# A change to a kernel

A Trainium2 kernel in raw Bass. Each change is traced through the code before it is run; then its result is given, and at the end why.

## The inputs

From the reference program:

~~~python
kernel_name = 'mk_dlrm_tower_d1_rec_r8_1ddd2b'
~~~

The reference program's inputs, by name, type and shape:

~~~text
dense_ctx: float32 [512, 16]
ids: int32 [512, 39]
tbl_0: float32 [1000, 16]
tbl_1: float32 [1250, 16]
tbl_2: float32 [1250, 16]
tbl_3: float32 [12500, 16]
tbl_4: float32 [125000, 16]
tbl_5: float32 [12500, 16]
tbl_6: float32 [1250, 16]
tbl_7: float32 [125000, 16]
tbl_8: float32 [1250, 16]
tbl_9: float32 [12500, 16]
tbl_10: float32 [1000, 16]
tbl_11: float32 [12500, 16]
tbl_12: float32 [1250, 16]
tbl_13: float32 [12500, 16]
tbl_14: float32 [1250, 16]
tbl_15: float32 [12500, 16]
tbl_16: float32 [125000, 16]
tbl_17: float32 [12500, 16]
tbl_18: float32 [125000, 16]
tbl_19: float32 [12500, 16]
tbl_20: float32 [125000, 16]
tbl_21: float32 [1000, 16]
tbl_22: float32 [12500, 16]
tbl_23: float32 [12500, 16]
tbl_24: float32 [1250, 16]
tbl_25: float32 [1000, 16]
tbl_26: float32 [125000, 16]
tbl_27: float32 [1250, 16]
tbl_28: float32 [125000, 16]
tbl_29: float32 [12500, 16]
tbl_30: float32 [1000, 16]
tbl_31: float32 [1250, 16]
tbl_32: float32 [1000, 16]
tbl_33: float32 [1250, 16]
tbl_34: float32 [125000, 16]
tbl_35: float32 [1000, 16]
tbl_36: float32 [1000, 16]
tbl_37: float32 [1250, 16]
tbl_38: float32 [1250, 16]
W_top1: float32 [400, 512]
b_top1: float32 [512]
W_top2: float32 [512, 256]
b_top2: float32 [256]
W_top3: float32 [256, 1]
L0_rec_f0: float32 [1521, 128]
L0_rec_f1: float32 [4992, 128]
L0_rec_f2: float32 [4992, 128]
~~~

## The kernel

This version passes the check below. Parts that the changes do not touch are left out, as marked.

~~~python
import concourse.bass as bass
from concourse import mybir
from contextlib import ExitStack
F0, D, MAPS = 39, 16, 128
B, CB, SB = 512, 32, 8
CHUNKS = B // CB
COLS = CB * D
SUBS = CB // SB
BT, PER_BT = 128, 128 // CB
PAIR, PAIRS = 2 * CB, B // (2 * CB)
PARTS = 3
FQ, XQ = (F0 + 3) // 4, 32
FH, XH = 2 * FQ, 2 * XQ
SHIFTS = (F0 + 1) // 2
T0 = (SHIFTS + 2) // 3
T0_ROWS = [min(3, SHIFTS - 3 * t) * F0 for t in range(T0)]
FG = (F0 + 3) // 4
GG = MAPS // 32
H1, H2 = 512, 256
GROUPS = 5
HALVES = SUBS * GROUPS
V_FIELDS = [(8 * i, 8 * i + 4) for i in range(GROUPS)]
A_FIELDS = [(8 * i + 4, min(8 * i + 8, F0)) for i in range(GROUPS)]
LAST_A = A_FIELDS[-1][1] - A_FIELDS[-1][0]
MACS = 1 + 4 * (GROUPS - 2)
SCALED = GROUPS + 1
TAIL = 5
W1_PIECES = [(0, 4), (4, 8), (8, 10)]
GATHER_AT, GATHER_STEPS = 3, 21
PACED_FROM, PACED_BY = 5, 0.6
SHIFT_BUFS = 4
Z0_AT = (2, 4, 7, 9, 12, 14, 15)
X1_AT = tuple(h + 1 for h in Z0_AT)
X1_HI_AT, X1_LO_AT, SUM0_AT = 17, 18, 19
XC_AT = 13
OUT2_AT = range(11, 27)
H1_AT, H1_ACT_AT = range(27, 27 + H1 // 128), 31
H2_AT, H2_ACT_AT = range(32, 32 + H2 // 128), 34
Y_AT = 35
S_AT = ((1, 4, 6, 9), (10, 12, 14, 17), (2, 6, 11, 17), (2, 6, 11, 17))
SPLIT_AT = (5, 8, 10, 13)
FIRST_SPLIT_AT = (11, 12, 13, 14)
X0_TURN_AT = (15, 17)
SEL_A = 0
SEL_B = SEL_A + 3 * F0
SEL_F = SEL_B + T0 * 3 * F0
SEL_3 = SEL_F + FG * 128
IDB = SEL_3 + F0 + 1
SEL_COLS = IDB + 128
def s_at(k):
    return [[h + i for h in S_AT[k % PER_BT]] for i in range(2)]
def mac_count(tile, i, j):
    return MACS * tile + (1 if i == 0 else 1 + 4 * (i - 1) + j + 1)
def shifts_in(n):
    return sum(T0_ROWS[m % T0] // F0 for m in range(n % SHIFT_BUFS, n + 1, SHIFT_BUFS))
SHIFTS_IN_BLOCK = PER_BT * SHIFTS // SHIFT_BUFS
def group_before(tile, i, back):
    return (tile, i - back) if i >= back else (tile - 1, i - back + GROUPS)
def dlrm_tower(nc, dense_t, ids, table_rows, first_ids, first_table_rows, tables, w0a, w0b, w1, w2, wt1, wt1d,
               wt2, wt3, bt1, bt2, sel, eye_mask, x1_dram, y):
    fp32, bf16, f32r, i32 = mybir.dt.float32, mybir.dt.bfloat16, mybir.dt.float32r, mybir.dt.int32
    ALU, ACT, AX = mybir.AluOpType, mybir.ActivationFunctionType, mybir.AxisListType
    with ExitStack() as ctx:
        def sb(name, shape, dt=fp32):
            return ctx.enter_context(nc.sbuf_tensor(name, shape, dt))
        def bank(name):
            return ctx.enter_context(nc.psum_tensor(name, [128, 512], fp32))
        def sem(name):
            return ctx.enter_context(nc.semaphore(name))
        sel_sb = sb("sel_sb", [128, SEL_COLS], bf16)
        sel_a = sel_sb[:, SEL_A:SEL_A + 3 * F0]
        eye_sb = sb("eye_sb", [128, 128 + SB])
        mask = eye_sb[:, 128:128 + SB]
        w0_sb = sb("w0_sb", [3 * F0, T0, MAPS])
        w1_hi = sb("w1_hi", [128, 4 * FG, MAPS], f32r)
        w1_lo = sb("w1_lo", [128, 4 * FG, MAPS], f32r)
        w2_sb = sb("w2_sb", [128, F0, MAPS])
        wt1_sb = sb("wt1_sb", [128, 3, H1])
        wt1d_sb = sb("wt1d_sb", [D, H1])
        wt2_sb = sb("wt2_sb", [128, H1 // 128, H2])
        wt3_sb = sb("wt3_sb", [128, H2 // 128])
        bt1_sb = sb("bt1_sb", [128, H1 // 128])
        bt2_sb = sb("bt2_sb", [128, H2 // 128])
        dense_sb = sb("dense_sb", [D, B])
# ... lines 85 to 97 left out
        z0_sb = sb("z0_sb", [3 * F0, 2, COLS])
# ... lines 99 to 101 left out
        x1_lo = sb("x1_lo", [128, 2, COLS], f32r)
        scaled = sb("scaled", [128, 2, SCALED, 4, MAPS])
        sums = sb("sums", [128, 2, 4, MAPS])
        pace = sb("pace", [128, 1, FH], i32)
        x2t = sb("x2t", [128, 2, SUBS, MAPS])
        diag_sb = sb("diag_sb", [128, 2, SB, F0 + 1])
        s_sb = sb("s_sb", [128, 4 * FG, BT])
        out0 = sb("out0", [128, B])
        out2 = sb("out2", [128, BT])
        h1_sb = sb("h1_sb", [128, H1 // 128, BT])
        h2_sb = sb("h2_sb", [128, H2 // 128, BT])
        y_sb = sb("y_sb", [1, B])
        v_ps = [bank("v_ps0"), bank("v_ps1")]
        a_ps = [bank("a_ps0"), bank("a_ps1")]
        pair_ps = bank("pair_ps")
        x1_ps = bank("x1_ps")
        turn_ps = bank("turn_ps")
        s_ps = bank("s_ps")
        first_banks = [pair_ps, s_ps]
        w1_banks = v_ps + a_ps
        eye_in = sem("eye_in")
        consts_in = sem("consts_in")
        first_ids_in = sem("first_ids_in")
        ids_in = sem("ids_in")
        w0_in = sem("w0_in")
        w1_in = [sem(f"w1_in{p}") for p in range(len(W1_PIECES))]
        late_in = sem("late_in")
        first_ids_moved = sem("first_ids_moved")
        first_in = [sem("first_in0"), sem("first_in1")]
        first_step = sem("first_step")
# ... lines 132 to 139 left out
        x0c_ready = sem("x0c_ready")
# ... lines 141 to 143 left out
        w1_lo_ready = sem("w1_lo_ready")
        pads_ready = sem("pads_ready")
        a_done = sem("a_done")
        a_ready = sem("a_ready")
        pair_done = sem("pair_done")
        b_in = [sem(f"b_in{b}") for b in range(SHIFT_BUFS)]
        z0_ready = sem("z0_ready")
        x1_step = sem("x1_step")
        x1_hi_ready = sem("x1_hi_ready")
        x1_lo_ready = sem("x1_lo_ready")
        sum0_done = sem("sum0_done")
        v_done = sem("v_done")
        a_group_done = sem("a_group_done")
        macs = sem("macs")
        scaled_ready = sem("scaled_ready")
        tail_step = sem("tail_step")
        x2t_ready = sem("x2t_ready")
        diag_ready = sem("diag_ready")
        s_done = sem("s_done")
        s_ready = sem("s_ready")
        out2_done = sem("out2_done")
        out2_ready = sem("out2_ready")
        h1_done = sem("h1_done")
        h1_ready = sem("h1_ready")
        h2_done = sem("h2_done")
        h2_ready = sem("h2_ready")
        y_done = sem("y_done")
        y_ready = sem("y_ready")
        y_stored = sem("y_stored")
        def parts_of(e, part):
            return e[:, :, :].rearrange("p d (u r) -> p d u r", u=2)[:, :, :, FQ * part:min(FQ * (part + 1), XQ)]
        LATE = 8
        def exists(t, k):
            return not isinstance(t, int) or 0 <= 4 * t + k < CHUNKS
        def slots(eng, one, first=None):
            one(0, -2)
            if first:
# ... lines 181 to 187 left out
            for k in range(1, PER_BT + 1):
                one(B // BT - 1, k)
            one(B // BT, 1)
        def mlp_step(t, k, h):
            if k == PER_BT:
                return t, h
            if k == 1 and (not isinstance(t, int) or t > 0):
                return t - 1, HALVES + h
            return None, None
        def tile_of(t, k, s):
            return SUBS * 4 * t + SUBS * k + s
        block = ctx.enter_context(nc.Block())
        @block.sync
        def _(sp):
            sp.dma_start(first_ids_sb[:, :, :], first_ids).then_inc(first_ids_in, 16)
            sp.dma_start(first_table_rows_sb[:, :, :], first_table_rows).then_inc(first_ids_in, 16)
            sp.dma_start(eye_sb[:, :], eye_mask).then_inc(eye_in, 16)
            for p, (lo, hi) in enumerate(W1_PIECES[0:2]):
                sp.dma_start(s_sb[:, GG * lo:GG * hi, :], w1[:, GG * lo:GG * hi, :]).then_inc(w1_in[p], 16)
            sp.dma_start(sel_sb[:, 0:SEL_F], sel.bitcast(bf16)[:, 0:SEL_F]).then_inc(consts_in, 16)
            sp.dma_start(sel_sb[:, SEL_3:SEL_COLS], sel.bitcast(bf16)[:, SEL_3:SEL_COLS]).then_inc(consts_in, 16)
# ... lines 209 to 212 left out
            lo, hi = W1_PIECES[2]
            sp.dma_start(s_sb[:, GG * lo:GG * hi, :], w1[:, GG * lo:GG * hi, :]).then_inc(w1_in[2], 16)
            sp.wait_ge(first_in[1], 16 * FQ)
            sp.dma_start(w2_sb[:, :, :], w2).then_inc(late_in, 16)
            sp.dma_start(wt1_sb[:, :, :], wt1).then_inc(late_in, 16)
            sp.dma_start(wt1d_sb[:, :], wt1d).then_inc(late_in, 16)
            sp.dma_start(wt2_sb[:, :, :], wt2).then_inc(late_in, 16)
            sp.dma_start(wt3_sb[:, :], wt3).then_inc(late_in, 16)
            sp.dma_start(bt1_sb[:, :], bt1).then_inc(late_in, 16)
            sp.dma_start(bt2_sb[:, :], bt2).then_inc(late_in, 16)
            sp.dma_start(dense_sb[:, :], dense_t).then_inc(late_in, 16)
            def slot(t, k):
                if k < 0 or not exists(t, k + 1):
                    return
                for q, rows in enumerate(T0_ROWS):
                    n = T0 * k + q
                    if q == 0:
                        sp.wait_ge(a_ready, 4 * t + k + 2)
                    if q >= SHIFT_BUFS:
                        sp.wait_ge(z0_ready, T0 * 4 * t + n + T0 - SHIFT_BUFS + 1)
                    for s in range(rows // F0):
                        at = 3 * q + s
                        sp.dma_start(b_sb[F0 * s:F0 * (s + 1), n % SHIFT_BUFS, :],
                                     a_sb[at:at + F0, :]).then_inc(b_in[n % SHIFT_BUFS], 16)
            slots(sp, slot)
            sp.wait_ge(y_ready, B // BT)
            sp.dma_start(y, y_sb[:, :]).then_inc(y_stored, 16)
            sp.wait_ge(y_stored, 16)
        @block.gpsimd
        def _(pool):
# ... lines 243 to 277 left out
            def slot(t, k):
                diag_at, copy_at = s_at(k)
                for h in range(HALVES):
                    if k % 2 == 1 and h == GATHER_AT + 1 and exists(t, k + 3):
                        pool.wait_ge(ids_moved, 2 * t + (k + 3) // 2)
                    if h in diag_at and exists(t, k - 1):
                        s = diag_at.index(h)
                        before = tile_of(t, k - 1, s)
                        pool.wait_ge(x0c_ready, 4 * t + k)
                        if not isinstance(t, int) or before >= 2:
                            pool.wait_ge(s_done, before - 1)
                        nc.gpsimd.tensor_tensor(
                            diag_sb[:, s % 2, :, :],
                            x0c[:, (k - 1) % 4, s:s + 1, :].broadcast_to([128, SB, F0 + 1]),
                            mask.rearrange("p (b a) -> p b a", a=1).broadcast_to([128, SB, F0 + 1]),
                            ALU.mult).then_inc(diag_ready, 1)
                    if k % 2 == 1 and h == GATHER_AT + 1 and exists(t, k + 3):
                        nc.gpsimd.tensor_tensor(pace[:, :, :], table_rows_sb[:, :, :], table_rows_sb[:, :, :],
                                                ALU.add)
                    if k % 2 == 1 and h >= GATHER_AT and exists(t, k + 3):
                        gather(2 * t + (k + 3) // 2, h - GATHER_AT)
                    step = h + HALVES - GATHER_AT
                    if k % 2 == 0 and k > -2 and step < GATHER_STEPS and exists(t, k + 2):
                        gather(2 * t + (k + 2) // 2, step)
            slots(pool, slot)
        @block.scalar
        def _(act):
            def turn_out(n):
                act.wait_ge(turned, n + 1)
                nc.scalar.activation(x0t[:, n, :].rearrange("p (s d b) -> p d s b", s=SUBS, d=D),
                                     turn_ps[:, :].rearrange("p (d s b) -> p d s b", d=D, s=SUBS),
                                     ACT.Copy).then_inc(x0t_ready, 1)
            def round_w1(p):
                lo, hi = W1_PIECES[p]
                for r in range(4):
                    act.wait_ge(w1_turned, 4 * p + r + 1)
                    nc.scalar.activation(w1_hi[:, 4 * lo + r:4 * hi:4, :],
                                         w1_banks[r][:, 0:(hi - lo) * MAPS].rearrange("p (i m) -> p i m", m=MAPS),
                                         ACT.Copy).then_inc(w1_hi_ready, 1)
            round_w1(0)
            round_w1(1)
            turn_out(0)
            def scale(t, k, s, bank, fields, to):
                lo, hi = fields
                for j in range(hi - lo):
                    last = nc.scalar.activation(scaled[:, s % 2, to, j, :], bank[:, j * MAPS:(j + 1) * MAPS],
                                                ACT.Copy, scale=x0c[:, k % 4, s, lo + j:lo + j + 1])
                last.then_inc(scaled_ready, 1)
            def slot(t, k):
                diag_at, copy_at = s_at(k)
                for h in range(HALVES):
                    tile, step = mlp_step(t, k, h)
                    if h in copy_at and exists(t, k - 1):
                        s = copy_at.index(h)
                        act.wait_ge(s_done, tile_of(t, k - 1, s) + 1)
                        at = (k - 1) % PER_BT * CB + s * SB
                        nc.scalar.activation(s_sb[:, 0:F0 + 1, at:at + SB].rearrange("p f b -> p b f"),
                                             s_ps[:, 0:SB * (F0 + 1)].rearrange("p (b f) -> p b f", b=SB),
                                             ACT.Copy).then_inc(s_ready, 1)
                    if h == XC_AT + 1 and exists(t, k + 1):
                        act.wait_ge(x0c_done, 4 * t + k + 2)
                        if not isinstance(t, int) or 4 * t + k + 1 >= 4:
                            act.wait_ge(diag_ready, tile_of(t, k - 2, 0))
                            act.wait_ge(x2t_ready, tile_of(t, k - 2, 0))
                        nc.scalar.activation(x0c[:, (k + 1) % 4, :, 0:F0],
                                             turn_ps[:, 0:SUBS * F0].rearrange("p (s f) -> p s f", s=SUBS),
                                             ACT.Copy).then_inc(x0c_ready, 1)
                    if h == X1_HI_AT and exists(t, k + 1):
                        act.wait_ge(x1_step, T0 * (4 * t + k + 2))
                        nc.scalar.activation(x1_hi[:, (k + 1) % 2, :], x1_ps[:, :], ACT.Copy).then_inc(x1_hi_ready, 1)
                    if k % 2 == 0 and k > -2 and h - 1 in X0_TURN_AT and exists(t, k + 2):
                        part = X0_TURN_AT.index(h - 1)
                        act.wait_ge(turned, 4 * t + k + 2 + part + 1)
                        for q in range(2):
                            last = nc.scalar.activation(
# ... lines 353 to 355 left out
                                [:, :, q, :, :], ACT.Copy)
                        last.then_inc(x0t_ready, 1)
                    if h == HALVES - 1 and k == -1:
                        turn_out(1)
                    if h == HALVES - 1 and exists(t, k + 2):
                        act.wait_ge(a_done, 4 * t + k + 3)
                        nc.scalar.activation(a_sb[:, :], pair_ps[0:3 * F0, :], ACT.Copy).then_inc(a_ready, 1)
                    if step == OUT2_AT[-1] + 1:
                        act.wait_ge(out2_done, tile + 1)
                        nc.scalar.activation(out2[:, :], s_ps[:, 0:BT], ACT.Copy).then_inc(out2_ready, 1)
                    if step == H1_ACT_AT:
                        act.wait_ge(late_in, 16 * LATE)
                        act.wait_ge(h1_done, tile + 1)
                        for m in range(H1 // 128):
                            last = nc.scalar.activation(h1_sb[:, m, :], turn_ps[:, m * BT:(m + 1) * BT], ACT.Relu,
                                                        bias=bt1_sb[:, m:m + 1])
                        last.then_inc(h1_ready, 1)
                    if step == H2_ACT_AT:
                        act.wait_ge(h2_done, tile + 1)
                        for m in range(H2 // 128):
                            last = nc.scalar.activation(h2_sb[:, m, :], pair_ps[:, m * BT:(m + 1) * BT], ACT.Relu,
                                                        bias=bt2_sb[:, m:m + 1])
                        last.then_inc(h2_ready, 1)
                    if step == Y_AT + 1:
                        act.wait_ge(y_done, tile + 1)
                        row = tile * BT if isinstance(t, int) else act.snap(tile * BT)
                        nc.scalar.activation(y_sb[:, bass.ds(row, BT)], turn_ps[0:1, 0:BT],
                                             ACT.Copy).then_inc(y_ready, 1)
                    if exists(t, k):
# ... lines 385 to 390 left out
                        if i == GROUPS - 1:
                            act.wait_ge(v_done, HALVES * 4 * t + n + 1)
                            scale(t, k, s, v_ps[n % 2], V_FIELDS[i], i)
                        act.wait_ge(a_group_done, HALVES * 4 * t + n + 1)
                        scale(t, k, s, a_ps[n % 2], A_FIELDS[i], i + 1 if i == GROUPS - 1 else i)
            slots(act, slot, lambda: round_w1(2))
        @block.vector
        def _(dve):
            def split(step, whole, rest, part, step_done, before, split_done):
                if step == 0:
                    nc.vector.tensor_copy(part(0), whole).then_inc(step_done, 1)
                    dve.wait_ge(step_done, before + 1)
                if step == 1:
                    nc.vector.tensor_tensor(rest, whole, part(0), ALU.subtract).then_inc(step_done, 1)
                    dve.wait_ge(step_done, before + 2)
                if step == 2:
                    nc.vector.tensor_copy(part(1), rest).then_inc(step_done, 1)
                    dve.wait_ge(step_done, before + 3)
                if step == 3:
                    nc.vector.tensor_tensor(part(2), rest, part(1), ALU.subtract).then_inc(split_done, 1)
            def split_first(n):
                dve.wait_ge(first_in[n], 16 * FQ)
                for step in range(4):
                    split(step, e_first[:, n, :, :].rearrange("p i d -> p d i"), e_rest[:, :, FQ * n:FQ * (n + 1)],
                          lambda part: parts_of(e_parts, part)[:, :, n, :], first_step, 3 * n, first_split)
            def split_pair(pair, step):
                if step == 0:
                    dve.wait_ge(e_in, 16 * FH * pair)
                    dve.wait_ge(turned, 2 * pair)
                split(step, e_sb[:, :, :].rearrange("p (u i) d -> p d u i", u=2),
                      e_rest[:, :, :].rearrange("p d (u i) -> p d u i", u=2),
                      lambda part: parts_of(e_parts, part), e_step, 3 * (pair - 1), e_split)
            def low_w1(p):
                lo, hi = W1_PIECES[p]
                for r in range(4):
                    dve.wait_ge(w1_hi_ready, 4 * p + r + 1)
                    nc.vector.tensor_tensor(w1_lo[:, 4 * lo + r:4 * hi:4, :],
                                            w1_banks[r][:, 0:(hi - lo) * MAPS].rearrange("p (i m) -> p i m", m=MAPS),
                                            w1_hi[:, 4 * lo + r:4 * hi:4, :].bitcast(fp32),
                                            ALU.subtract).then_inc(w1_lo_ready, 1)
            low_w1(0)
            dve.wait_ge(pads_ready, 4)
            split_first(0)
            dve.wait_ge(w0_in, 32)
            nc.vector.tensor_tensor(w0_sb[:, :, :], w0_raw[:, 0, :, :], w0_raw[:, 1, :, :],
                                    ALU.add).then_inc(w0_ready, 1)
            def sum_tile(t, k, s, step):
                tile = tile_of(t, k, s)
                part, acc = scaled[:, s % 2, :, :, :], sums[:, s % 2, :, :]
                if step == 0:
                    dve.wait_ge(scaled_ready, SCALED * tile + 4)
                    nc.vector.tensor_tensor(part[:, 0:2, :, :], part[:, 0:2, :, :], part[:, 2:4, :, :],
                                            ALU.add).then_inc(tail_step, 1)
                if step == 1:
                    dve.wait_ge(tail_step, TAIL * tile + 1)
                    dve.wait_ge(scaled_ready, SCALED * tile + SCALED)
                    flat = part.rearrange("p g f m -> p (g f) m")
                    nc.vector.tensor_tensor(flat[:, 0:4 + LAST_A, :], flat[:, 0:4 + LAST_A, :],
                                            flat[:, 16:20 + LAST_A, :], ALU.add).then_inc(tail_step, 1)
                if step == 2:
                    dve.wait_ge(tail_step, TAIL * tile + 2)
                    nc.vector.tensor_tensor(part[:, 0, :, :], part[:, 0, :, :], part[:, 1, :, :],
                                            ALU.add).then_inc(tail_step, 1)
                if step == 3:
                    dve.wait_ge(tail_step, TAIL * tile + 3)
                    dve.wait_ge(macs, mac_count(tile, GROUPS - 2, 3))
                    nc.vector.tensor_tensor(acc, acc, part[:, 0, :, :], ALU.add).then_inc(tail_step, 1)
                if step == 4:
                    dve.wait_ge(tail_step, TAIL * tile + 4)
                    nc.vector.tensor_tensor(acc[:, 0:2, :], acc[:, 0:2, :], acc[:, 2:4, :],
                                            ALU.add).then_inc(tail_step, 1)
                    dve.wait_ge(tail_step, TAIL * tile + 5)
                    if not isinstance(t, int) or 4 * t + k >= 2:
                        dve.wait_ge(s_done, tile - 2 * SUBS + 1)
                    nc.vector.tensor_tensor(x2t[:, k % 2, s, :], acc[:, 0, :], acc[:, 1, :],
                                            ALU.add).then_inc(x2t_ready, 1)
            def slot(t, k):
                for h in range(HALVES):
                    s, i = h // GROUPS, h % GROUPS
                    before = (k, s - 1) if s > 0 else (k - 1, SUBS - 1)
                    if h in Z0_AT and k != -1 and exists(t, k + 1):
                        q = Z0_AT.index(h)
                        rows = T0_ROWS[q]
                        n0 = T0 * 4 * t + T0 * (k + 1) + q
                        n = T0 * k + q
                        buf = n % SHIFT_BUFS
                        dve.wait_ge(b_in[buf], 16 * SHIFTS_IN_BLOCK * t + 16 * shifts_in(n))
                        dve.wait_ge(x1_step, n0 - 1)
                        nc.vector.tensor_tensor(z0_sb[0:rows, q % 2, :], b_sb[0:rows, buf, :], a_sb[0:rows, :],
                                                ALU.mult).then_inc(z0_ready, 1)
                    if exists(t, before[0]) and (exists(t, k) or s == 0):
                        sum_tile(t, before[0], before[1], i)
                    if exists(t, k):
                        n = HALVES * k + h
                        tile = tile_of(t, k, s)
                        lo, hi = V_FIELDS[i]
                        if h == 0:
                            dve.wait_ge(x0c_ready, 4 * t + k + 1)
                        if i < GROUPS - 1:
                            dve.wait_ge(v_done, HALVES * 4 * t + n + 1)
                        if i == 0:
                            if not isinstance(t, int) or tile >= 2:
                                dve.wait_ge(x2t_ready, tile - 1)
                            nc.vector.tensor_tensor(
                                sums[:, s % 2, :, :], v_ps[n % 2][:, :].rearrange("p (f m) -> p f m", f=4),
                                x0c[:, k % 4, s, lo:hi].rearrange("p (f a) -> p f a", a=1)
                                .broadcast_to([128, 4, MAPS]), ALU.mult).then_inc(macs, 1)
                        elif i < GROUPS - 1:
                            for j in range(4):
                                if i == 1 and j == 0:
                                    dve.wait_ge(macs, mac_count(tile, 0, 0))
                                if i > 1 and j in (0, 3):
                                    dve.wait_ge(macs, mac_count(tile, i - 1, 2 if j == 0 else 3))
                                nc.vector.scalar_tensor_tensor(
                                    out=sums[:, s % 2, j, :], in0=v_ps[n % 2][:, j * MAPS:(j + 1) * MAPS],
                                    scalar=x0c[:, k % 4, s, lo + j:lo + j + 1], in1=sums[:, s % 2, j, :],
                                    op0=ALU.mult, op1=ALU.add).then_inc(macs, 1)
                    if h == X1_LO_AT and exists(t, k + 1):
                        dve.wait_ge(x1_hi_ready, 4 * t + k + 2)
                        nc.vector.tensor_tensor(x1_lo[:, (k + 1) % 2, :], x1_ps[:, :],
                                                x1_hi[:, (k + 1) % 2, :].bitcast(fp32),
                                                ALU.subtract).then_inc(x1_lo_ready, 1)
                    if h == SUM0_AT and exists(t, k + 1):
                        at = (4 * t + k + 1) * CB
                        nc.vector.tensor_reduce(
                            out0[:, bass.ds(at, CB)].rearrange("p (s b) -> p s b", s=SUBS),
                            x1_ps[:, :].rearrange("p (s d b) -> p s b d", s=SUBS, d=D),
                            axis=AX.X, op=ALU.add).then_inc(sum0_done, 1)
                    split_at = FIRST_SPLIT_AT if isinstance(t, int) and t == 0 and k == 0 else SPLIT_AT
                    if k % 2 == 0 and k > -2 and h in split_at and exists(t, k + 2):
                        split_pair(2 * t + (k + 2) // 2, split_at.index(h))
            def first_pairs():
                low_w1(1)
                dve.wait_ge(w0_ready, 1)
                dve.wait_ge(a_ready, 1)
                for i, rows in enumerate(T0_ROWS):
                    dve.wait_ge(pair_done, i + 1)
                    nc.vector.tensor_tensor(z_first[0:rows, i, :], first_banks[i % 2][0:rows, :],
                                            a_sb[0:rows, :], ALU.mult).then_inc(z0_ready, 1)
                split_first(1)
                low_w1(2)
            slots(dve, slot, first_pairs)
        @block.tensor
        def _(pe):
            pe.wait_ge(eye_in, 16)
            def turn_first(n):
                pe.wait_ge(first_split, n + 1)
                if n > 0:
                    pe.wait_ge(x0t_ready, n)
                    pe.wait_ge(x0c_ready, 1)
                for d in range(D):
                    for q in range(4):
                        rows = slice(XQ * q, XQ * (q + 1))
                        mm = nc.tensor.matmul(turn_ps[rows, CB * d:CB * (d + 1)],
                                              e_parts[rows, d, XQ * n:XQ * (n + 1)],
                                              sel_sb[rows, IDB + XQ * q:IDB + XQ * (q + 1)], start=True, stop=True)
                mm.then_inc(turned, 1)
            def turn_w1(p):
                lo, hi = W1_PIECES[p]
                pe.wait_ge(w1_in[p], 16)
                raw = s_sb[:, GG * lo:GG * hi, :].rearrange("p (i j) m -> p i j m", j=GG)
                for n in range(GG):
                    for r in range(4):
                        if p > 0 and n == 0:
                            pe.wait_ge(w1_lo_ready, 4 * (p - 1) + r + 1)
                        j, rows = (r + n) % GG, slice(32 * r, 32 * r + 32)
                        mm = nc.tensor.matmul(w1_banks[r][32 * j:32 * j + 32, 0:(hi - lo) * MAPS]
# ... lines 558 to 560 left out
                        if n == GG - 1:
                            mm.then_inc(w1_turned, 1)
            turn_w1(0)
            turn_w1(1)
            pe.wait_ge(consts_in, 32)
            turn_first(0)
            def x0t_events(t, k):
                return 1 if isinstance(t, int) and 4 * t + k == 0 else 4 * t + 2 * (k // 2 + 1)
            def wait_x0_turned(t, k):
                pairs = 2 * t + (k + 1) // 2 + 1
                pe.wait_ge(x0t_ready, 2 * (pairs if not isinstance(t, int) else min(pairs, PAIRS)))
            def group(acc, t, k, s, fields):
                lo, hi = fields
                cols = slice(128 * s, 128 * s + 128)
                to = acc[:, 0:(hi - lo) * MAPS]
                high, low = x1_hi[:, k % 2, cols], x1_lo[:, k % 2, cols]
                w_high = w1_hi[:, lo:hi, :].rearrange("g f m -> g (f m)")
                w_low = w1_lo[:, lo:hi, :].rearrange("g f m -> g (f m)")
                nc.tensor.matmul(to, high, w_high, start=True, stop=False)
                nc.tensor.matmul(to, high, w_low, start=False, stop=False)
                return nc.tensor.matmul(to, low, w_high, start=False, stop=True)
            def slot(t, k):
                diag_at, copy_at = s_at(k)
                for h in range(HALVES):
                    tile, step = mlp_step(t, k, h)
                    turns_x0 = k % 2 == 0 and k > -2 and h in X0_TURN_AT and exists(t, k + 2)
                    if turns_x0:
                        if h == X0_TURN_AT[0]:
                            pe.wait_ge(e_split, 2 * t + (k + 2) // 2)
                            pe.wait_ge(x0c_ready, 4 * t + k + 2)
                        else:
                            pe.wait_ge(x0t_ready, 4 * t + k + 3)
                    if k == -1 and h == HALVES - 2:
                        turn_first(1)
                    if h in X1_AT and k != -1 and exists(t, k + 1):
                        q = X1_AT.index(h)
                        rows = T0_ROWS[q]
                        pe.wait_ge(z0_ready, T0 * 4 * t + T0 * (k + 1) + q + 1)
                        if q == 0:
                            pe.wait_ge(sum0_done, 4 * t + k + 1)
                        nc.tensor.matmul(x1_ps[:, :], w0_sb[0:rows, q, :], z0_sb[0:rows, q % 2, :],
                                         start=(q == 0), stop=(q == T0 - 1)).then_inc(x1_step, 1)
                    if h == XC_AT and exists(t, k + 1):
                        pe.wait_ge(x0t_ready, x0t_events(t, k + 1))
                        if k != -1:
                            wait_x0_turned(t, k)
                        if tile is not None and k == 1:
                            pe.wait_ge(h1_ready, tile + 1)
                        if k == 2 and (not isinstance(t, int) or t > 0):
                            pe.wait_ge(y_ready, t)
                        for s in range(SUBS):
                            mm = nc.tensor.matmul(turn_ps[:, F0 * s:F0 * (s + 1)],
                                                  x0t[:, (k + 1) % 4, 128 * s:128 * s + 128],
                                                  sel_sb[:, SEL_3:SEL_3 + F0], start=True, stop=True)
                        mm.then_inc(x0c_done, 1)
                    if h == HALVES - 1 and exists(t, k + 2):
                        pe.wait_ge(x0t_ready, x0t_events(t, k + 2))
                        if tile is not None and k == 1:
                            pe.wait_ge(h2_ready, tile + 1)
                        nc.tensor.matmul(pair_ps[0:3 * F0, :], sel_a, x0t[:, (k + 2) % 4, :],
                                         start=True, stop=True).then_inc(a_done, 1)
                    if step is not None and step in OUT2_AT:
                        q = OUT2_AT.index(step)
                        if q == 0:
                            pe.wait_ge(late_in, 16 * LATE)
                            pe.wait_ge(s_ready, tile_of(t, PER_BT, 0))
                        for f in range(F0 * q // len(OUT2_AT), F0 * (q + 1) // len(OUT2_AT)):
                            mm = nc.tensor.matmul(s_ps[:, 0:BT], w2_sb[:, f, :], s_sb[:, f, :],
                                                  start=(f == 0), stop=(f == F0 - 1))
                        if f == F0 - 1:
                            mm.then_inc(out2_done, 1)
                    if step is not None and step in H1_AT:
                        m = H1_AT.index(step)
                        if m == 0:
                            pe.wait_ge(out2_ready, tile + 1)
                            pe.wait_ge(sum0_done, 4 * tile + 4)
                            wait_x0_turned(t, k)
                        cols = slice(m * 128, (m + 1) * 128)
                        to = turn_ps[:, m * BT:(m + 1) * BT]
                        nc.tensor.matmul(to, wt1_sb[:, 0, cols], out0[:, bass.ds(tile * BT, BT)],
                                         start=True, stop=False)
# ... lines 642 to 645 left out
                        if m == len(H1_AT) - 1:
                            mm.then_inc(h1_done, 1)
                    if step is not None and step in H2_AT:
                        m = H2_AT.index(step)
                        if m == 0:
                            pe.wait_ge(h1_ready, tile + 1)
                            if exists(t, k + 1):
                                pe.wait_ge(a_ready, 4 * t + k + 2)
                        for q in range(H1 // 128):
                            mm = nc.tensor.matmul(pair_ps[:, m * BT:(m + 1) * BT], wt2_sb[:, q, m * 128:(m + 1) * 128],
                                                  h1_sb[:, q, :], start=(q == 0), stop=(q == H1 // 128 - 1))
                        if m == len(H2_AT) - 1:
                            mm.then_inc(h2_done, 1)
                    if step == Y_AT:
                        pe.wait_ge(h2_ready, tile + 1)
                        if exists(t, k + 1):
                            pe.wait_ge(x0c_ready, 4 * t + k + 2)
                        for q in range(H2 // 128):
                            mm = nc.tensor.matmul(turn_ps[0:1, 0:BT], wt3_sb[:, q:q + 1], h2_sb[:, q, :],
                                                  start=(q == 0), stop=(q == H2 // 128 - 1))
                        mm.then_inc(y_done, 1)
                    if exists(t, k):
                        s, i = h // GROUPS, h % GROUPS
                        n = HALVES * k + h
                        if isinstance(t, int) and t == 0 and n == 0:
                            pe.wait_ge(w1_lo_ready, 4 * len(W1_PIECES))
                        if h == 0:
                            pe.wait_ge(x1_lo_ready, 4 * t + k + 1)
                        if not isinstance(t, int) or HALVES * 4 * t + n >= 2:
                            at, last = group_before(tile_of(t, k, s), i, 2)
                            if last == GROUPS - 1:
                                pe.wait_ge(scaled_ready, SCALED * at + SCALED - 1)
                            else:
                                pe.wait_ge(macs, mac_count(at, last, 3))
                        group(v_ps[n % 2], t, k, s, V_FIELDS[i]).then_inc(v_done, 1)
                        if not isinstance(t, int) or HALVES * 4 * t + n >= 2:
                            pe.wait_ge(scaled_ready, SCALED * at + (SCALED if last == GROUPS - 1 else last + 1))
                        group(a_ps[n % 2], t, k, s, A_FIELDS[i]).then_inc(a_group_done, 1)
                    if turns_x0:
                        part = X0_TURN_AT.index(h)
                        for d in range(D // 2):
                            for half in range(2):
                                rows = slice(XH * half, XH * (half + 1))
                                mm = nc.tensor.matmul(turn_ps[rows, PAIR * d:PAIR * (d + 1)],
                                                      e_parts[rows, D // 2 * part + d, :],
                                                      sel_sb[rows, IDB + XH * half:IDB + XH * half + PAIR],
                                                      start=True, stop=True)
                        mm.then_inc(turned, 1)
                    if h in diag_at and exists(t, k - 1):
                        s = diag_at.index(h)
                        before = tile_of(t, k - 1, s)
                        if s == 0 and tile is not None and k == 1:
                            pe.wait_ge(out2_ready, tile + 1)
                        pe.wait_ge(diag_ready, before + 1)
                        pe.wait_ge(x2t_ready, before + 1)
                        if not isinstance(t, int) or before > 0:
                            pe.wait_ge(s_ready, before)
                        nc.tensor.matmul(s_ps[:, 0:SB * (F0 + 1)], x2t[:, (k - 1) % 2, s, :],
                                         diag_sb[:, s % 2, :, :].rearrange("p b f -> p (b f)"),
                                         start=True, stop=True).then_inc(s_done, 1)
            def first_pairs():
                def select(i):
                    if i >= 2:
                        pe.wait_ge(z0_ready, i - 1)
                    nc.tensor.matmul(first_banks[i % 2][0:T0_ROWS[i], :],
                                     sel_sb[:, SEL_B + 3 * F0 * i:SEL_B + 3 * F0 * i + T0_ROWS[i]],
                                     x0t[:, 0, :], start=True, stop=True).then_inc(pair_done, 1)
                pe.wait_ge(a_ready, 1)
                for i in range(2):
                    select(i)
                pe.wait_ge(w0_ready, 1)
                for i, rows in enumerate(T0_ROWS):
                    if i + 2 < T0:
                        select(i + 2)
                    pe.wait_ge(z0_ready, i + 1)
                    nc.tensor.matmul(x1_ps[:, :], w0_sb[0:rows, i, :], z_first[0:rows, i, :],
                                     start=(i == 0), stop=(i == T0 - 1)).then_inc(x1_step, 1)
                    if i == T0 - 2:
                        turn_w1(2)
# ... lines 725 to 744 left out
def kernel(dense_ctx, ids, W_top1, b_top1, W_top2, b_top2, W_top3, L0_rec_f0, L0_rec_f1, L0_rec_f2, **tables):
# ... lines 746 to 750 left out
    def pair_rows(w, mirrored):
        out = np.zeros((3 * F0, T0, MAPS), np.float32)
        for s in range(1 if mirrored else 0, SHIFTS):
            g = (f + s) % F0
            out[s % 3 * F0 + f, s // 3] = w[g * F0 + f if mirrored else f * F0 + g]
        return out
# ... lines 757 to 759 left out
    def by_groups(a, groups):
        a = np.concatenate([a, np.zeros((len(a), 4 * FQ - F0), np.int32)], axis=1)
        a = a.reshape(-1, 128 // groups, groups, 4 * FQ // groups)
        return a.transpose(2, 1, 0, 3).reshape(128, -1, 4 * FQ // groups)
    sizes = [len(tables[f"tbl_{i}"]) for i in range(F0)]
    table_rows = np.tile(np.array([sum(sizes[:i]) for i in range(F0)], np.int32), (PAIR, 1))
# ... lines 766 to 788 left out
    a = {n: nc.dram_tensor(n, x.shape, mybir.dt.from_np(x.dtype), kind="ExternalInput").ap() for n, x in arrays.items()}
    y = nc.dram_tensor("out_y", (1, B), mybir.dt.float32, kind="ExternalOutput").ap()
    x1_dram = nc.dram_tensor("x1_dram", (2, MAPS, COLS), mybir.dt.float32, kind="Internal").ap()
# ... lines 792 to 798 left out
~~~

## The check

Each version is built for the chip and then run in the instruction-level simulator with its race detector on. The run must end, and the outputs must be finite and agree with the reference within bounds. A version can fail by a data race, a semaphore race, a deadlock, NaN or inf, wrong values, a read of memory that it has not written, or a refusal by the build. The simulator fills memory that was never written with NaN and refuses most reads of bytes that still belong to an earlier tile.

## Change 1, to the kernel above

~~~diff
--- before.py
+++ after.py
@@ -41,6 +41,8 @@
 SPLIT_AT = (5, 8, 10, 13)
 FIRST_SPLIT_AT = (11, 12, 13, 14)
 X0_TURN_AT = (15, 17)
+LAST_CHUNKS = ((0,), (1,), (), (2, 3))
+ROUNDS = (F0 + 3) // 4
 SEL_A = 0
 SEL_B = SEL_A + 3 * F0
 SEL_F = SEL_B + T0 * 3 * F0
@@ -108,6 +110,8 @@
         s_sb = sb("s_sb", [128, 4 * FG, BT])
         out0 = sb("out0", [128, B])
         out2 = sb("out2", [128, BT])
+        fold_sb = sb("fold_sb", [128, CB])
+        x3_sb = sums[:, 0, :, :]
         h1_sb = sb("h1_sb", [128, H1 // 128, BT])
         h2_sb = sb("h2_sb", [128, H2 // 128, BT])
         y_sb = sb("y_sb", [1, B])
@@ -119,6 +123,8 @@
         s_ps = bank("s_ps")
         first_banks = [pair_ps, s_ps]
         w1_banks = v_ps + a_ps
+        last_banks = v_ps + a_ps
+        x3_banks = (pair_ps, x1_ps)
         eye_in = sem("eye_in")
         consts_in = sem("consts_in")
         first_ids_in = sem("first_ids_in")
@@ -162,6 +168,12 @@
         s_done = sem("s_done")
         s_ready = sem("s_ready")
         out2_done = sem("out2_done")
+        fold_ready = sem("fold_ready")
+        x3_done = sem("x3_done")
+        x3_ready = sem("x3_ready")
+        last_h1_done = sem("last_h1_done")
+        last_h1_ready = sem("last_h1_ready")
+        last_h2_done = sem("last_h2_done")
         out2_ready = sem("out2_ready")
         h1_done = sem("h1_done")
         h1_ready = sem("h1_ready")
@@ -194,6 +206,9 @@
             if k == 1 and (not isinstance(t, int) or t > 0):
                 return t - 1, HALVES + h
             return None, None
+        def last_steps(t, k, h):
+            tile, step = mlp_step(t, k, h)
+            return isinstance(tile, int) and tile == B // BT - 1
         def tile_of(t, k, s):
             return SUBS * 4 * t + SUBS * k + s
         block = ctx.enter_context(nc.Block())
@@ -323,10 +338,31 @@
                     last = nc.scalar.activation(scaled[:, s % 2, to, j, :], bank[:, j * MAPS:(j + 1) * MAPS],
                                                 ACT.Copy, scale=x0c[:, k % 4, s, lo + j:lo + j + 1])
                 last.then_inc(scaled_ready, 1)
+            def copy_x3(c):
+                act.wait_ge(x3_done, c + 1)
+                act.wait_ge(x2t_ready, SUBS * CHUNKS - 1)
+                nc.scalar.activation(x3_sb[:, c, :], x3_banks[c % 2][:, MAPS * (c // 2):MAPS * (c // 2 + 1)],
+                                     ACT.Copy).then_inc(x3_ready, 1)
+            def last_maps():
+                act.wait_ge(out2_done, B // BT)
+                nc.scalar.activation(out2[:, :], turn_ps[:, 0:BT], ACT.Copy).then_inc(out2_ready, 1)
+                for m in range(H1 // 128):
+                    act.wait_ge(last_h1_done, m + 1)
+                    nc.scalar.activation(h1_sb[:, m, :], last_banks[m][:, 0:BT], ACT.Relu,
+                                         bias=bt1_sb[:, m:m + 1]).then_inc(last_h1_ready, 1)
+                for m in range(H2 // 128):
+                    act.wait_ge(last_h2_done, m + 1)
+                    last = nc.scalar.activation(h2_sb[:, m, :], [pair_ps, x1_ps][m][:, 0:BT], ACT.Relu,
+                                                bias=bt2_sb[:, m:m + 1])
+                last.then_inc(h2_ready, 1)
+                act.wait_ge(y_done, B // BT)
+                nc.scalar.activation(y_sb[:, B - BT:B], turn_ps[0:1, 0:BT], ACT.Copy).then_inc(y_ready, 1)
             def slot(t, k):
                 diag_at, copy_at = s_at(k)
                 for h in range(HALVES):
                     tile, step = mlp_step(t, k, h)
+                    if last_steps(t, k, h):
+                        step = None
                     if h in copy_at and exists(t, k - 1):
                         s = copy_at.index(h)
                         act.wait_ge(s_done, tile_of(t, k - 1, s) + 1)
@@ -334,6 +370,11 @@
                         nc.scalar.activation(s_sb[:, 0:F0 + 1, at:at + SB].rearrange("p f b -> p b f"),
                                              s_ps[:, 0:SB * (F0 + 1)].rearrange("p (b f) -> p b f", b=SB),
                                              ACT.Copy).then_inc(s_ready, 1)
+                        if last_steps(t, k, h):
+                            for c in LAST_CHUNKS[s]:
+                                copy_x3(c)
+                            if s == SUBS - 1:
+                                last_maps()
                     if h == XC_AT + 1 and exists(t, k + 1):
                         act.wait_ge(x0c_done, 4 * t + k + 2)
                         if not isinstance(t, int) or 4 * t + k + 1 >= 4:
@@ -431,6 +472,9 @@
             low_w1(0)
             dve.wait_ge(pads_ready, 4)
             split_first(0)
+            dve.wait_ge(eye_in, 16)
+            nc.vector.tensor_reduce(fold_sb[:, :], eye_sb[:, 0:128].rearrange("p (j b) -> p b j", j=4),
+                                    axis=AX.X, op=ALU.add).then_inc(fold_ready, 1)
             dve.wait_ge(w0_in, 32)
             nc.vector.tensor_tensor(w0_sb[:, :, :], w0_raw[:, 0, :, :], w0_raw[:, 1, :, :],
                                     ALU.add).then_inc(w0_ready, 1)
@@ -579,10 +623,69 @@
                 nc.tensor.matmul(to, high, w_high, start=True, stop=False)
                 nc.tensor.matmul(to, high, w_low, start=False, stop=False)
                 return nc.tensor.matmul(to, low, w_high, start=False, stop=True)
+            last_tile = B // BT - 1
+            def x3_rounds(c):
+                if c >= 2:
+                    pe.wait_ge(x3_ready, c - 1)
+                for r in range(ROUNDS):
+                    for j in range(4):
+                        f = 4 * r + j
+                        if f < F0:
+                            mm = nc.tensor.matmul(x3_banks[c % 2][CB * j:CB * (j + 1), MAPS * (c // 2):MAPS * (c // 2 + 1)],
+                                                  s_sb[:, f, CB * c:CB * (c + 1)], w2_sb[:, f, :],
+                                                  start=(r == 0), stop=(f + 4 >= F0))
+                mm.then_inc(x3_done, 1)
+            def fold(c):
+                pe.wait_ge(x3_ready, c + 1)
+                return nc.tensor.matmul(turn_ps[:, CB * c:CB * (c + 1)], x3_sb[:, c, :], fold_sb[:, :],
+                                        start=True, stop=True)
+            def h1_part(m, w, x, start=False, stop=False):
+                return nc.tensor.matmul(last_banks[m][:, 0:BT], w[:, m * 128:(m + 1) * 128], x, start=start, stop=stop)
+            def last_block(s):
+                if s == 0:
+                    pe.wait_ge(fold_ready, 1)
+                    pe.wait_ge(late_in, 16 * LATE)
+                    pe.wait_ge(s_ready, tile_of(last_tile, PER_BT - 1, 0))
+                    pe.wait_ge(sum0_done, CHUNKS)
+                    pe.wait_ge(a_ready, CHUNKS)
+                    pe.wait_ge(x0c_ready, CHUNKS)
+                if s == 2:
+                    pe.wait_ge(macs, mac_count(tile_of(last_tile, PER_BT, 0) - 1, GROUPS - 2, 3))
+                    pe.wait_ge(scaled_ready, SCALED * tile_of(last_tile, PER_BT, 0))
+                    for m in range(H1 // 128):
+                        h1_part(m, wt1_sb[:, 0, :], out0[:, last_tile * BT:B], start=True)
+                        h1_part(m, wt1d_sb, dense_sb[:, last_tile * BT:B])
+                for c in LAST_CHUNKS[s]:
+                    if c == 3:
+                        pe.wait_ge(s_ready, tile_of(last_tile, PER_BT, 0))
+                    x3_rounds(c)
+                if s == SUBS - 1:
+                    for c in range(3):
+                        fold(c)
+                    for m in range(H1 // 128):
+                        h1_part(m, wt1_sb[:, 1, :], s_sb[:, F0, :])
+                    fold(3).then_inc(out2_done, 1)
+                    pe.wait_ge(out2_ready, B // BT)
+                    for m in range(H1 // 128):
+                        h1_part(m, wt1_sb[:, 2, :], out2[:, :], stop=True).then_inc(last_h1_done, 1)
+                    for q in range(H1 // 128):
+                        pe.wait_ge(last_h1_ready, q + 1)
+                        for m, bank in enumerate((pair_ps, x1_ps)):
+                            mm = nc.tensor.matmul(bank[:, 0:BT], wt2_sb[:, q, m * 128:(m + 1) * 128],
+                                                  h1_sb[:, q, :], start=(q == 0), stop=(q == H1 // 128 - 1))
+                            if q == H1 // 128 - 1:
+                                mm.then_inc(last_h2_done, 1)
+                    pe.wait_ge(h2_ready, B // BT)
+                    for q in range(H2 // 128):
+                        mm = nc.tensor.matmul(turn_ps[0:1, 0:BT], wt3_sb[:, q:q + 1], h2_sb[:, q, :],
+                                              start=(q == 0), stop=(q == H2 // 128 - 1))
+                    mm.then_inc(y_done, 1)
             def slot(t, k):
                 diag_at, copy_at = s_at(k)
                 for h in range(HALVES):
                     tile, step = mlp_step(t, k, h)
+                    if last_steps(t, k, h):
+                        step = None
                     turns_x0 = k % 2 == 0 and k > -2 and h in X0_TURN_AT and exists(t, k + 2)
                     if turns_x0:
                         if h == X0_TURN_AT[0]:
@@ -592,14 +695,6 @@
                             pe.wait_ge(x0t_ready, 4 * t + k + 3)
                     if k == -1 and h == HALVES - 2:
                         turn_first(1)
-                    if h in X1_AT and k != -1 and exists(t, k + 1):
-                        q = X1_AT.index(h)
-                        rows = T0_ROWS[q]
-                        pe.wait_ge(z0_ready, T0 * 4 * t + T0 * (k + 1) + q + 1)
-                        if q == 0:
-                            pe.wait_ge(sum0_done, 4 * t + k + 1)
-                        nc.tensor.matmul(x1_ps[:, :], w0_sb[0:rows, q, :], z0_sb[0:rows, q % 2, :],
-                                         start=(q == 0), stop=(q == T0 - 1)).then_inc(x1_step, 1)
                     if h == XC_AT and exists(t, k + 1):
                         pe.wait_ge(x0t_ready, x0t_events(t, k + 1))
                         if k != -1:
@@ -629,6 +724,31 @@
                                                   start=(f == 0), stop=(f == F0 - 1))
                         if f == F0 - 1:
                             mm.then_inc(out2_done, 1)
+                    if exists(t, k):
+                        s, i = h // GROUPS, h % GROUPS
+                        n = HALVES * k + h
+                        if isinstance(t, int) and t == 0 and n == 0:
+                            pe.wait_ge(w1_lo_ready, 4 * len(W1_PIECES))
+                        if h == 0:
+                            pe.wait_ge(x1_lo_ready, 4 * t + k + 1)
+                        if not isinstance(t, int) or HALVES * 4 * t + n >= 2:
+                            at, last = group_before(tile_of(t, k, s), i, 2)
+                            if last == GROUPS - 1:
+                                pe.wait_ge(scaled_ready, SCALED * at + SCALED - 1)
+                            else:
+                                pe.wait_ge(macs, mac_count(at, last, 3))
+                        group(v_ps[n % 2], t, k, s, V_FIELDS[i]).then_inc(v_done, 1)
+                        if not isinstance(t, int) or HALVES * 4 * t + n >= 2:
+                            pe.wait_ge(scaled_ready, SCALED * at + (SCALED if last == GROUPS - 1 else last + 1))
+                        group(a_ps[n % 2], t, k, s, A_FIELDS[i]).then_inc(a_group_done, 1)
+                    if h in X1_AT and k != -1 and exists(t, k + 1):
+                        q = X1_AT.index(h)
+                        rows = T0_ROWS[q]
+                        pe.wait_ge(z0_ready, T0 * 4 * t + T0 * (k + 1) + q + 1)
+                        if q == 0:
+                            pe.wait_ge(sum0_done, 4 * t + k + 1)
+                        nc.tensor.matmul(x1_ps[:, :], w0_sb[0:rows, q, :], z0_sb[0:rows, q % 2, :],
+                                         start=(q == 0), stop=(q == T0 - 1)).then_inc(x1_step, 1)
                     if step is not None and step in H1_AT:
                         m = H1_AT.index(step)
                         if m == 0:
@@ -664,23 +784,6 @@
                             mm = nc.tensor.matmul(turn_ps[0:1, 0:BT], wt3_sb[:, q:q + 1], h2_sb[:, q, :],
                                                   start=(q == 0), stop=(q == H2 // 128 - 1))
                         mm.then_inc(y_done, 1)
-                    if exists(t, k):
-                        s, i = h // GROUPS, h % GROUPS
-                        n = HALVES * k + h
-                        if isinstance(t, int) and t == 0 and n == 0:
-                            pe.wait_ge(w1_lo_ready, 4 * len(W1_PIECES))
-                        if h == 0:
-                            pe.wait_ge(x1_lo_ready, 4 * t + k + 1)
-                        if not isinstance(t, int) or HALVES * 4 * t + n >= 2:
-                            at, last = group_before(tile_of(t, k, s), i, 2)
-                            if last == GROUPS - 1:
-                                pe.wait_ge(scaled_ready, SCALED * at + SCALED - 1)
-                            else:
-                                pe.wait_ge(macs, mac_count(at, last, 3))
-                        group(v_ps[n % 2], t, k, s, V_FIELDS[i]).then_inc(v_done, 1)
-                        if not isinstance(t, int) or HALVES * 4 * t + n >= 2:
-                            pe.wait_ge(scaled_ready, SCALED * at + (SCALED if last == GROUPS - 1 else last + 1))
-                        group(a_ps[n % 2], t, k, s, A_FIELDS[i]).then_inc(a_group_done, 1)
                     if turns_x0:
                         part = X0_TURN_AT.index(h)
                         for d in range(D // 2):
@@ -703,6 +806,8 @@
                         nc.tensor.matmul(s_ps[:, 0:SB * (F0 + 1)], x2t[:, (k - 1) % 2, s, :],
                                          diag_sb[:, s % 2, :, :].rearrange("p b f -> p (b f)"),
                                          start=True, stop=True).then_inc(s_done, 1)
+                        if last_steps(t, k, h):
+                            last_block(s)
             def first_pairs():
                 def select(i):
                     if i >= 2:
~~~

### Trace

1. Hunks in order.
- Constants `LAST_CHUNKS = ((0,), (1,), (), (2, 3))` and `ROUNDS = 10`.
- `fold_sb` [128, 32] fp32 (128 bytes a partition), and `x3_sb` as a view of `sums[:, 0, :, :]`.
- `last_banks` = v_ps0, v_ps1, a_ps0, a_ps1, and `x3_banks` = pair_ps, x1_ps.
- Six semaphores: fold_ready, x3_done, x3_ready, last_h1_done, last_h1_ready, last_h2_done.
- `last_steps`, true for mlp tile 3.
- ACT: `copy_x3`, `last_maps`, `step = None` in the last steps, calls after the `s_ready` copies.
- DVE: a reduce of `eye_sb[:, 0:128]` into `fold_sb`.
- PE: `x3_rounds`, `fold`, `h1_part`, `last_block`, `step = None`, and a call after each last diag matmul.
- PE: the v/a group block moves from after Y to after OUT2, and the X1 matmul moves from before XC to just after the groups.

2. Which slots are affected? `mlp_step` gives tile 3 for slot(3,4) and slot(4,1). A symbolic t fails `isinstance(tile, int)`. In slot(3,4), `exists(3,4)` asks for chunk 16 and is false, while `exists(3,3)` is true. `s_at(4)` uses `S_AT[0]`: diag at h = 1, 4, 6, 9, copies at 2, 5, 7, 10. In slot(4,1), `exists(4,0)` is false, so no second `last_block` occurs. The middle of `slots` is left out; its printed tail issues these two slots with integers.

3. Does moving groups before X1 close a wait cycle? For k = 0, h = 3: group 3 waits for the macs and scales of group 1. DVE's slot 1 needs only v_done from group 1 and earlier work. X1 q=0 then waits for z0 made at DVE h = 2, which precedes DVE's macs at 2. At h = 8, X1 q=2 needs z0 from DVE h = 7, which needs x1_step for q=0, issued at PE h = 3. At h = 16, q=6 needs z0 from h = 15 and x1_step through q=4, issued at PE h = 13. Group 16 needs only group 14's consumers. No wait points forward.

4. Do the moved X1 and groups lose protection? X1 q=0 keeps `sum0_done >= 4t+k+1`, after DVE's x1_lo read, itself after x1_hi. ACT's x1_hi at h = 17 waits for all seven x1_step increments. The skill's TensorE page states that matmuls start and complete in program order, so earlier groups have finished reading the other x1 buffer of the previous chunk. The group block carries all its macs and scaled_ready waits with it.

5. Do groups before H1/H2/Y stall the MLP? H1 is at h = 7..10, ACT answers at 11, H2 is at 12 and 13, ACT answers at 14, Y is at 15. Group 12 needs ACT's scales of group 10, before ACT's wait for h1_done at 11. Group 15 needs ACT's slot 13, before its y wait at 16. The cycle question closes. ACT's lines 385 to 390 are left out; the printed waits index group n within the same h.

6. Is `fold_sb` right and written first? DVE waits `eye_in` 16 and sums `(j b)` over j: fold[p,b] is 1 where p % 32 == b, provided the first 128 columns are the identity (host setup left out). PE waits `fold_ready` 1. The operands are SBUF fp32 on DVE, with a free-axis reduce.

7. last_block(0), h = 1. The waits are late_in 128 (eight DMAs), s_ready 60, sum0_done 16, a_ready 16, x0c_ready 16. Each chunk gives one of the last three, so 16 is reached. Tile 60 is chunk 15's first, so s_ready 60 covers chunks 12 to 14, columns 0:96. The a_ready wait protects pair_ps from the a_sb copy; tile 2's h2 reads ended before Y, through `h2_ready` 3. turn_ps: x0c_ready 16, and y_ready 3 was waited at XC for k = 2.

8. `x3_rounds(0)`: output is pair_ps[32j:32j+32, 0:128], stationary s_sb [128,32], moving w2 [128,128]. Could four open groups in one bank clear each other? The zero region in the Trainium skill's PSUM page is the bank times the 32-partition quadrants written, and each j has its own quadrant. For j = 3 the last f is 35, stop because 35+4 >= 39; for j = 0..2 it is 36..38. The increment sits on f = 38, the last issued. All 39 fields enter once.

9. ACT h = 2: the tile 60 copy gives s_ready 61, then `copy_x3(0)` waits x3_done 1 and x2t_ready 63. Does x3_sb overwrite live sums? Even s uses sums[:,0]; its last user is tile 62, whose x2t increment is the 63rd. Tile 63 uses sums[:,1]. DVE's tile 62 summing ends in slot(3,3) at h = 19, independent of this ACT copy. DVE starts no tile 64. The overwrite is ordered.

10. h = 4: diag 61 needs s_ready 61, made before copy_x3(0). `x3_rounds(1)` writes x1_ps; sum0_done 16 and the earlier `x1_lo_ready` 16 wait free it. ACT h = 5 gives s_ready 62, then x3_ready 2. h = 6: diag 62, then `last_block(2)` waits macs 13*63+13 = 832 and scaled_ready 384. Both are the full totals for 64 tiles, so all four v/a banks have been read. DVE and ACT reach these totals in slot(3,3). H1 groups open with out0 (K=128, columns 384:512) and dense (K=16); nothing else touches those banks.

11. h = 9: diag 63 needs s_ready 63, given at ACT h = 7. `x3_rounds(2)` waits x3_ready 1, then writes pair_ps 128:256. Its start clears bits, not data, and columns 0:128 have been copied already. PE waits s_ready 64, which ACT makes at h = 10 before `copy_x3(2)`. `x3_rounds(3)` waits x3_ready 2. ACT reads pair_ps while PE writes x1_ps: different banks. No cycle.

12. Folds write turn_ps[:, 32c:32c+32] = x3ᵀ fold, [maps, samples], the same orientation as old out2. Repeated starts harm no completed columns. `fold(3)` waits x3_ready 4 and gives out2_done 4, after the other three in order. Columns [:, F0] of s_sb are complete by s_ready 64. The original pairing of wt1 slices with s_sb, out2 and dense is in left-out lines 642 to 645; slice 0 with out0 matches the printed one.

13. ACT copies turn_ps to out2, out2_ready 4. PE finishes bank m, increments, and ACT reads bank m while PE writes m+1. Could H2 race with the x3 copies? x3_ready 4 precedes it. H2 waits last_h1_ready 1..4; last_h2_done becomes 1 for pair_ps, 2 for x1_ps, read in that order. h2_ready becomes 4. Y rewrites turn_ps after out2_ready 4. y_done 4 and y_ready 4 meet ACT's and SP's waits. h1_ready stays 3; no last-tile wait asks for 4. Old readers of h1_sb, h2_sb and out2 ended before ACT's earlier h2_done, y_done and h1_done waits at 3.

14. Forecast: no fault is found. The riskiest new access is ACT writing `x3_sb` over `sums[:, 0]`, closed by `act.wait_ge(x2t_ready, SUBS * CHUNKS - 1)`; next is bank reuse, closed by the totals 832 and 384. The remaining doubt lies in left-out weight slices and builder rules. The version should pass.

Verdict before the run: it passes the check (chance of passing: 90 in 100).

### Result

The version passed the check. It also gave the right result on a Trainium2 chip.

## Why change 1 passed

A near version failed with a data race:

~~~text
PsumBankConflict: PSUM bank conflict (core 0): Activation READ(pair_ps) and the earlier PE WRITE(pair_ps) both use PSUM bank 4, partitions 0-31, and nothing orders them: the earlier instruction is PE instruction #2824 and engine Activation is only synchronized with PE instructions through #2814.
Prior Instruction I-9555 :  PE Matmult out=[dt.float32@pair_ps_set+128:[[512, 32], [1, 128]]] in=[dt.float32@w2_sb_set+1024:[[4992, 128], [1, 128]], dt.float32@s_sb_set+1056:[[5120, 128], [1, 32]]] start_tensor_calc=False stop_tensor_calc=False tile_size=(128, 32) tile_position=(0, 0) 
[cut]
~~~

From that version to this one:

~~~diff
--- before.py
+++ after.py
@@ -125,4 +125,5 @@
         w1_banks = v_ps + a_ps
         last_banks = v_ps + a_ps
+        x3_banks = (pair_ps, x1_ps)
         eye_in = sem("eye_in")
         consts_in = sem("consts_in")
@@ -341,5 +342,6 @@
                 act.wait_ge(x3_done, c + 1)
                 act.wait_ge(x2t_ready, SUBS * CHUNKS - 1)
-                nc.scalar.activation(x3_sb[:, c, :], pair_ps[:, MAPS * c:MAPS * (c + 1)], ACT.Copy).then_inc(x3_ready, 1)
+                nc.scalar.activation(x3_sb[:, c, :], x3_banks[c % 2][:, MAPS * (c // 2):MAPS * (c // 2 + 1)],
+                                     ACT.Copy).then_inc(x3_ready, 1)
             def last_maps():
                 act.wait_ge(out2_done, B // BT)
@@ -624,9 +626,11 @@
             last_tile = B // BT - 1
             def x3_rounds(c):
+                if c >= 2:
+                    pe.wait_ge(x3_ready, c - 1)
                 for r in range(ROUNDS):
                     for j in range(4):
                         f = 4 * r + j
                         if f < F0:
-                            mm = nc.tensor.matmul(pair_ps[CB * j:CB * (j + 1), MAPS * c:MAPS * (c + 1)],
+                            mm = nc.tensor.matmul(x3_banks[c % 2][CB * j:CB * (j + 1), MAPS * (c // 2):MAPS * (c // 2 + 1)],
                                                   s_sb[:, f, CB * c:CB * (c + 1)], w2_sb[:, f, :],
                                                   start=(r == 0), stop=(f + 4 >= F0))
@@ -643,4 +647,5 @@
                     pe.wait_ge(late_in, 16 * LATE)
                     pe.wait_ge(s_ready, tile_of(last_tile, PER_BT - 1, 0))
+                    pe.wait_ge(sum0_done, CHUNKS)
                     pe.wait_ge(a_ready, CHUNKS)
                     pe.wait_ge(x0c_ready, CHUNKS)
@@ -648,5 +653,4 @@
                     pe.wait_ge(macs, mac_count(tile_of(last_tile, PER_BT, 0) - 1, GROUPS - 2, 3))
                     pe.wait_ge(scaled_ready, SCALED * tile_of(last_tile, PER_BT, 0))
-                    pe.wait_ge(sum0_done, CHUNKS)
                     for m in range(H1 // 128):
                         h1_part(m, wt1_sb[:, 0, :], out0[:, last_tile * BT:B], start=True)
~~~

The easiest place to break was the last tile's overlap of PE's chunk sums with ACT's copies. The Trainium skill's PSUM page forbids two engines in one bank and quadrant at once, even at different columns.

In the near version every chunk used `pair_ps[CB * j:CB * (j + 1), MAPS * c:MAPS * (c + 1)]`. The message's write has `pair_ps_set+128`, `w2_sb_set+1024` and `s_sb_set+1056`. Since 1024 = 8 × 128 and 1056 = 8 × 128 + 32, this is f = 8 of chunk 1, on partitions 0-31. The ACT read is likely `copy_x3(0)`. ACT was synchronized through #2814; the diag matmul and nine chunk 1 matmuls (f = 0 to 8) make the ten up to #2824. Disjoint columns gave no protection.

Here `x3_banks[c % 2]` puts chunk 1 in `x1_ps` while ACT reads chunk 0 in `pair_ps`. `pe.wait_ge(x3_ready, c - 1)` asks for 1 before chunk 2 reuses `pair_ps`, and 2 before chunk 3 reuses `x1_ps`. Of the chunk writes, ACT's read of chunk 2 can meet only PE's write of chunk 3, in the other bank; the folds that follow write `turn_ps`. Since `x1_ps` is now used from chunk 1, `pe.wait_ge(sum0_done, CHUNKS)` moved from block 2 to block 0, ahead of that first write.

The trace in hindsight. The forecast was right. Steps 10 and 11 decided it: they follow the two banks, the `x3_ready` waits of 1 and 2, and "different banks". The argument is spelled out only for chunks 2 and 3; chunks 0 and 1, where the near version failed, follow from the same line. Step 14 ranked the `sums` overwrite first instead.

The totals recount: 13 × 63 + 13 = 832, 6 × 64 = 384, tile 60 for chunk 15, and x2t_ready 63 for tile 62.

Steps 2, 5, 6 and 12 rested partly on left-out lines. The pass and the chip run settle the doubts about the `wt1` slices, the identity columns behind `fold_sb`, and the build.

To carry over. When a change lets ACT copy one finished piece out of PSUM while PE accumulates the next, compare the bank and quadrant of the two, not the columns. With alternating banks, check also the wait before each bank's reuse and before its first new use.
